# A change to a kernel

A Trainium2 kernel in raw Bass. Each change is traced through the code before it is run; then its result is given, and at the end why.

## The inputs

From the reference program:

~~~python
kernel_name = 'mk_audio_tower_d4_tok_audfeat512_r4_a65d64'
~~~

The reference program's inputs, by name, type and shape:

~~~text
x: float32 [4, 750, 23]
L0_tok_W: float32 [128, 115]
L0_tok_b: float32 [128]
L0_tok_gamma: float32 [128]
L0_tok_beta: float32 [128]
L0_attn_w_q: float32 [128, 512]
L0_attn_w_k: float32 [128, 512]
L0_attn_w_v: float32 [128, 512]
L0_attn_w_out: float32 [512, 128]
L0_attn_b_out: float32 [128]
L0_ffn_Ws: float32 [128, 8]
L0_ffn_bs: float32 [8]
L0_ffn_W1: float32 [8, 128, 512]
L0_ffn_b1: float32 [8, 512]
L0_ffn_W2: float32 [8, 512, 128]
L0_ffn_b2: float32 [8, 128]
L1_attn_W_qkv: float32 [128, 384]
L1_attn_b_qkv: float32 [384]
L1_attn_W_proj: float32 [128, 128]
L1_attn_b_proj: float32 [128]
L1_ffn_expert_weights: float32 [1024, 2]
L1_ffn_expert_indices: int32 [1024, 2]
L1_ffn_w1: float32 [8, 128, 512]
L1_ffn_w2: float32 [8, 512, 128]
L2_attn_Wqkv: float32 [128, 256]
L2_attn_bqkv: float32 [256]
L2_attn_Wv: float32 [128, 2048]
L2_attn_bv: float32 [2048]
L2_attn_Wo: float32 [2048, 128]
L2_attn_bo: float32 [128]
L2_attn_lq1: float32 [16]
L2_attn_lk1: float32 [16]
L2_attn_lq2: float32 [16]
L2_attn_lk2: float32 [16]
L2_ffn_router_w: float32 [16, 128]
L2_ffn_router_b: float32 [16]
L2_ffn_w1: float32 [16, 512, 128]
L2_ffn_b1: float32 [16, 512]
L2_ffn_w2: float32 [16, 128, 512]
L2_ffn_b2: float32 [16, 128]
L3_attn_W_qk: float32 [128, 128]
L3_attn_W_v: float32 [128, 128]
L3_attn_b_v: float32 [128]
L3_ffn_rc_w1: float32 [128, 128, 3]
L3_ffn_rc_b1: float32 [128]
L3_ffn_rc_w2: float32 [10, 128, 3]
L3_ffn_rc_b2: float32 [10]
L3_ffn_sh_w1: float32 [512, 128, 9]
L3_ffn_sh_b1: float32 [512]
L3_ffn_sh_w2: float32 [128, 512, 1]
L3_ffn_sh_b2: float32 [128]
L3_ffn_e_w1: float32 [10, 128, 512]
L3_ffn_e_b1: float32 [10, 512]
L3_ffn_e_w2: float32 [10, 512, 128]
L3_ffn_e_b2: float32 [10, 128]
L3_ffn_ln_g: float32 [128]
L3_ffn_ln_b: float32 [128]
~~~

## The kernel

This version passes the check below. Parts that the changes do not touch are left out, as marked.

~~~python
import math
from contextlib import ExitStack
import concourse.bass as bass
from concourse import mybir
F32 = mybir.dt.float32
F16 = mybir.dt.float16
BF16 = mybir.dt.bfloat16
I32 = mybir.dt.int32
U32 = mybir.dt.uint32
ALU = mybir.AluOpType
ACT = mybir.ActivationFunctionType
AX = mybir.AxisListType
P = 128
B, T_IN, D_IN, CTX = 4, 750, 23, 5
T = T_IN - CTX + 1
NT = 6
TP = NT * P
NTT = B * NT
LAST = T - (NT - 1) * P
HALF = 3 * P
SC = T // 2
HALO = 32
XW = HALO + TP + HALO
H0, DH0 = 8, 64
H1, DH1, WIN = 8, 16, 192
NF = 4
# ... lines 27 to 65 left out
MIXES = [Mix("L0", 8, 1, NTT, B * T), Mix("L1", 8, 2, 9, 1024),
         Mix("L2", 16, 2, NTT, B * T), Mix("L3", 10, 2, NTT, B * T)]
MID = B * TP // 2
MAXB = max(m.blocks for m in MIXES)
GB = 4
XG = 4
class Ring:
    def __init__(self, nc, ctx, name, shape):
        self.t = ctx.enter_context(nc.psum_tensor(name, shape, F32))
        self.full = ctx.enter_context(nc.semaphore(name + "_full"))
        self.free = ctx.enter_context(nc.semaphore(name + "_free"))
        self.fills = 0
def build(nc, a, xs_dram, ys_dram, out):
    ctx = ExitStack()
    with ctx:
        def sb(name, shape, dt=F32):
            return ctx.enter_context(nc.sbuf_tensor(name, shape, dt))
        def sem(name):
            return ctx.enter_context(nc.semaphore(name))
        wide = [Ring(nc, ctx, f"wide{i}", [P, 2, 512]) for i in range(2)]
# ... lines 86 to 88 left out
        xn = sb("xn", [P, NTT, P])
        xT = sb("xT", [P, B, XW])
# ... lines 91 to 94 left out
        before = sb("before", [P, P])
# ... lines 96 to 101 left out
        nhalf = sb("nhalf", [P, NT])
        WSHAPES = {
            "tokW": [CTX * D_IN, P], "tokv": [P, 3],
            "wq": [P, H0 * DH0], "wk": [P, H0 * DH0], "wv": [P, H0 * DH0], "wo": [P, NF, P],
            "bo": [1, P],
            "Ws0": [P, 8], "bs0": [8, 1], "b2_0": [8, P],
            "wqkv1": [P, 3 * P], "bqk1": [P, 2], "bv1": [1, P], "wp1": [P, P], "bp1": [1, P],
            "wqk2": [P, 2 * P], "bqk2": [P, 2], "wvT2": [P, 16, P], "bv2": [P, 16],
            "wo2": [P, 16, P], "bo2": [1, P], "lam": [P, 4, 16],
            "rw2": [P, 16], "rb2": [16, 1], "b2_2": [16, P],
            "wqk3": [P, P], "wv3": [P, P], "bv3": [1, P],
            "rc1": [P, 3, P], "rcb1": [P, 1], "rc2": [P, 3, 10], "rcb2": [10, 1],
# ... lines 114 to 120 stand in the diff
            v = shared[:, used[0]:used[0] + n]
            used[0] += n
            assert used[0] <= AREA
            if len(dims) == 2:
                v = v.rearrange("p (a b) -> p a b", a=dims[0])
            if len(dims) == 3:
                v = v.rearrange("p (a b c) -> p a b c", a=dims[0], b=dims[1])
            return v
# ... lines 129 to 137 left out
        lgT = sb("lgT", [16, TP])
# ... lines 139 to 144 left out
        gw = sb("gw", [P, NTT, 2])
# ... lines 146 to 152 left out
        used[0] = 0
# ... lines 154 to 164 left out
        used[0] = 2 * 4096
        wmask = part(3 * WIN, 3, WIN)
        used[0] = 0
# ... lines 168 to 174 left out
        used[0] = masks_end
# ... lines 176 to 179 left out
        used[0] = 0
# ... lines 181 to 185 left out
        wvo, bvo = part(P), part(P)
        used[0] = 0
# ... lines 188 to 190 left out
        rel = part(TP)
        used[0] = 0
# ... lines 193 to 195 left out
        used[0] -= NT * (P + MAXB)
        w1c = part(2 * 4 * P, 2, 4 * P)
        e3, r3 = part(2 * NF * P, 2, NF, P), part(NF * P, NF, P)
        ge_end = shared[:, used[0] - 1536:used[0] - 1536 + MAXB * 16]
        sent, pre = part(NTT * 16), part(NTT * 16)
        used[0] -= 2 * NTT * 16
        yo = part(XG * P, XG, P)
        used[0] += 2 * NTT * 16 - XG * P
        ysent = part(2 * NTT * 16)
        used[0] -= 2 * NTT * 16
        gT = part(2 * 4 * P, 2, 4 * P)
        bsum, bpre, bb = part(4 * 16, 4, 16), part(5 * 16, 5, 16), part(4 * 16, 4, 16)
        scan = part(2 * 32, 2, 32)
        nblk, bstart, blk_e = part(16), part(16), part(MAXB)
        pos = part(2 * NTT)
        slot_f, blk_f = sb("slot_f", [P, 2 * NTT], F16), sb("blk_f", [P, 2 * NTT], F16)
        bias = part(NF * MAXB, NF, MAXB)
        biasm = part(NF * MAXB, NF, MAXB)
        xg, xgT = part(XG * P, XG, P), part(2 * P, 2, P)
# ... lines 215 to 222 stand in the diff
        idx = sb("idx", [P, MAXB], I32)
        used[0] = AREA - 2 * NTT * P
        yg = part(2 * NTT * P, 2, NTT, P)
        zt = yg[:, 0]
        loaded = {k: sem("ld_" + k) for k in
                  ("patch", "tok", "attn0", "mix0", "attn1", "mix1", "attn2", "mix2", "attn3", "mix3")}
        experts_in = {m.name: sem("experts_in_" + m.name) for m in MIXES}
        b1_in = {k: sem("b1_in_" + k) for k in ("L0", "L2", "L3")}
        xs_out = sem("xs_out")
        xg_in = [sem(f"xg_in{i}") for i in range(XG)]
        ys_out = [sem(f"ys_out{i}") for i in range(XG)]
        yg_in = {(m.name, b, k): sem(f"yg_in_{m.name}_{b}_{k}") for m in MIXES for b in range(B) for k in range(m.k)}
        combined = sem("combined")
        idx_ready = sem("idx_ready")
        gates_ready = sem("gates_ready")
# ... lines 238 to 243 stand in the diff
        var_ready = sem("var_ready")
        xn_ready = sem("xn_ready")
        v_step = sem("v_step")
        v_to_pe = sem("v_to_pe")
        probs_ready = sem("probs_ready")
        elu_ready = sem("elu_ready")
        max_ready = sem("max_ready")
        exp_ready = sem("exp_ready")
        parts_ready = sem("parts_ready")
        bq8_ready = sem("bq8_ready")
        heads_ready = sem("heads_ready")
        v1_ready = sem("v1_ready")
        tables_clear = sem("tables_clear")
        stage_done = sem("stage_done")
        out_done = sem("out_done")
        fill_of = {}
        parts_at = {}
        free_of = {}
# ... lines 262 to 264 left out
        load_list = (
            group("patch", [(patches[k * D_IN + lo:k * D_IN + hi, :, :], xd[lo:hi, :, k:k + T])
# ... lines 267 to 297 left out
        def _(pe):
            v_n = [0]
            def opened(ring):
                if ring.fills:
                    pe.wait_ge(ring.free, ring.fills)
            def filled(ring, ins, key=None):
                ins.then_inc(ring.full, 1)
                ring.fills += 1
                fill_of[key] = (ring.full, ring.fills)
                free_of[key] = (ring.free, ring.fills)
            def taken(ring):
                pe.wait_ge(ring.free, ring.fills)
            def moved(*key):
                pe.wait_ge(*free_of[key])
# ... lines 312 to 314 left out
            def mm(o, l, r, start=True, stop=True):
                return pe.matmul(o, l, r, start=start, stop=stop)
# ... lines 317 to 352 left out
            def xs(b, t0, n):
                return xT[:, b, HALO + t0:HALO + t0 + n]
# ... lines 355 to 479 left out
            def invert(m, beside=lambda i: None):
                opened(accs[1])
                todo = chunks(m)
                for i, (k, tiles) in enumerate(todo):
                    from_dve()
                    for j in range(len(tiles)):
                        last = i == len(todo) - 1 and j == len(tiles) - 1
                        ins = mm(accs[1].t[:, 0:m.blocks], slot_hot[:, i % 2, j, :], blk_hot[:, i % 2, j, 0:m.blocks],
                                 i == 0 and j == 0, last)
                    if i < len(todo) - 1:
                        ins.then_inc(table_used, 1)
                        beside(i)
                filled(accs[1], ins, (m.name, "idx"))
# ... lines 493 to 510 left out
            def expert_blocks(m, b2=None):
# ... lines 512 to 772 left out
            norm_turn("F3", B - 1)
            for b in range(B):
                turned("F3", b)
            for b in range(B):
                ring = wide[b % 2]
                opened(ring)
                for half in range(2):
                    for k in range(3):
                        ins = mm(ring.t[:, half, 0:HALF], W["rc1"][:, k, :], xs(b, half * HALF + k - 1, HALF), k == 0, k == 2)
                filled(ring, ins, ("rc1", b))
            taken(wide[0])
            taken(wide[1])
            for b in range(B):
                for half in range(2):
                    opened(turn[half])
                    for k in range(3):
                        ins = mm(turn[half].t[0:10, 0:HALF], W["rc2"][:, k, :],
# ... lines 790 to 835 stand in the diff
                if g == "mix1":
                    sp.wait_ge(tables_clear, 1)
                sp.dma_start(dst, src).then_inc(loaded[g], 16)
            ys_n = [0] * XG
            def experts(m, which):
                for e in which:
                    o = weights(m)[:, e, :]
                    sp.dma_start(o[:, 0:4 * P], a[m.name + "w1"][e]).then_inc(experts_in[m.name], 16)
                    sp.dma_start(o[:, 4 * P:].rearrange("p (c n) -> p c n", c=NF),
# ... lines 845 to 853 left out
            for i, m in enumerate(MIXES):
# ... lines 855 to 857 left out
                for b in seqs[i]:
# ... lines 859 to 861 left out
                    sp.dma_start(xs_dram[b * TP:(b + 1) * TP, :].rearrange("(j p) d -> p j d", p=P),
                                 xn[:, b * NT:(b + 1) * NT, :]).then_inc(xs_out, 16)
                if B - 1 not in seqs[i]:
                    after_attention(i, m)
                for j in range(m.blocks):
                    sp.wait_ge(*free_of[m.name, "down", j])
                    sp.dma_start(ys_dram[j * P:(j + 1) * P, :], yo[:, j % XG, :]).then_inc(ys_out[j % XG], 16)
            for b in range(B):
# ... lines 870 to 872 left out
                sp.dma_start(out[b, (NT - 1) * P:T, :], h[0:LAST, b * NT + NT - 1, :]).then_inc(out_done, 16)
            sp.wait_ge(out_done, 32 * B)
        @block.gpsimd
        def _(pl):
            n = [0]
            def step(ins):
                n[0] += 1
                ins.then_inc(pool_step, 1)
                pl.wait_ge(pool_step, n[0])
# ... lines 882 to 929 left out
            def gather_blocks(m):
# ... lines 931 to 933 left out
                for j in range(m.blocks):
                    if j >= XG:
                        pl.wait_ge(*fill_of[m.name, "xt", j - XG])
                    pl.indirect_dma_start(xg[:, j % XG, :], None, xs_dram,
                                          bass.IndirectOffsetOnAxis(ap=idx[:, j:j + 1].bitcast(U32), axis=0),
                                          bounds_check=B * TP - 1, oob_is_err=False).then_inc(xg_in[j % XG], 16)
# ... lines 940 to 944 left out
            def gather_results(m, b):
                for k in range(m.k):
                    for g in batch_tiles(m, b):
                        pl.indirect_dma_start(yg[:, k + 2 - m.k, g, :], None, ys_dram[0:m.blocks * P, :],
                                              bass.IndirectOffsetOnAxis(ap=pos_i[:, k, g:g + 1].bitcast(U32), axis=0),
                                              bounds_check=m.blocks * P - 1, oob_is_err=False)\
                          .then_inc(yg_in[m.name, b, k], 16)
            def rsqrt():
                rn[0] += 1
                pl.wait_ge(var_ready, rn[0])
                pl.tensor_tensor(rstd[:, :], ve[:, :], nhalf[:, :], ALU.pow).then_inc(rstd_ready, 1)
            def value_parts(b):
                for q in range(3):
                    pl.wait_ge(*free_of["A1v", b, q])
                    r = v1r[0:96, q, :].rearrange("p (s h d) -> p s h d", s=4, h=H1)
                    step(pl.tensor_copy(v1[b % 2][0:96, q, :, :, 1, :], r))
                    step(pl.tensor_tensor(r, r, v1[b % 2][0:96, q, :, :, 1, :], ALU.subtract))
                    ins = pl.tensor_copy(v1[b % 2][0:96, q, :, :, 2, :], r)
                ins.then_inc(v1_ready, 1)
            def norms(layer):
                m = MIXES[layer - 1]
                if layer:
                    results_out(m)
                    gather_results(m, 0)
                for what, b in NORMS:
                    if what[1] == str(layer):
                        rsqrt()
                        if layer == 3 and (what, b) == ("A3", 0):
                            step(pl.iota(rel[:, :], pattern=[[1, TP]], base=-(NT - 1) * P, channel_multiplier=-1,
                                     allow_small_or_imprecise_dtypes=True))
                            step(pl.tensor_scalar(rel[:, :], rel[:, :], 0.5, None, ALU.mult))
                            pl.affine_select(out=rel[:, :], in_=rel[:, :], compare_op=ALU.is_ge, fill=NEG,
                                         base=(NT - 1) * P, pattern=[[-1, TP]], channel_multiplier=1).then_inc(consts_ready, 1)
                        if layer and what[0] == "A" and b + 1 < B:
# ... lines 979 to 984 stand in the diff
            pl.wait_ge(stage_done, 3)
            pl.memset(k1[:, :], 0.0).then_inc(consts_ready, 1)
# ... lines 987 to 1001 stand in the diff
            max_n = [0]
            def evac(ring, key, dst, src, func=ACT.Copy, last=True, **kw):
                act.wait_ge(*fill_of[key])
                ins = act.activation(dst, src, func, **kw)
                if last:
                    ins.then_inc(ring.free, 1)
            def norm_turn(stage, b):
                for half in range(2):
                    n = HALF if half == 0 else T - HALF
                    evac(turn[half], (stage, "norm", b, half),
                         xT[:, b, HALO + half * HALF:HALO + half * HALF + n], turn[half].t[:, 0:n])
            def logits(stage, q):
                m = MIXES[int(stage[1])]
                bias = W[{"L0": "bs0", "L2": "rb2", "L3": "rcb2"}[m.name]]
                for half in range(2):
                    evac(turn[half], (stage, "lgT", q, half), lgT[0:m.experts, half * HALF:(half + 1) * HALF],
                         turn[half].t[0:m.experts, 0:HALF], ACT.Identity, bias=bias[:, 0:1])
# ... lines 1019 to 1066 left out
            def gate_rows(m, s):
                q, ring = s - GB, turn[(s + 1) % 2]
                if 0 <= q < NTT // 4:
                    if q >= 2:
                        act.wait_ge(*fill_of[m.name, "gb", q - 2])
# ... lines 1072 to 1075 left out
            def expert_blocks(m):
                for j in range(m.blocks):
                    if j >= 3:
                        act.wait_ge(*fill_of[m.name, "down", j - 3])
                    if m.name == "L1":
                        evac(wide[j % 2], (m.name, "up", j), flat(hidb[:, j % 3, :, :]), wide[j % 2].t[:, 0, :], ACT.Gelu)
                        continue
                    for c in range(NF):
                        evac(wide[j % 2], (m.name, "up", j), hidb[:, j % 3, c, :],
                             wide[j % 2].t[:, 0, c * P:(c + 1) * P], ACT.Gelu, last=c == NF - 1,
                             bias=bias[:, c, j:j + 1])
                    gate_rows(m, j + 1)
# ... lines 1088 to 1096 left out
            def rounded(key, dst, src):
                act.wait_ge(*fill_of[key])
                act.activation(dst, src, ACT.Copy).then_inc(parts_ready, 1)
                part_n[0] += 1
                part_of[key] = part_n[0]
            def project1(b):
                act.wait_ge(*fill_of["A1qk", b, 0])
                for hd in range(H1):
                    if hd == H1 - 1:
                        act.wait_ge(heads_ready, b + 1)
                    ins = act.activation(qm[:, hd, HALF:TP], wide[0].t[:, 1, 0:HALF], ACT.Identity,
                                         scale=hmask[:, hd:hd + 1], bias=bq8[:, hd:hd + 1])
                ins.then_inc(wide[0].free, 1)
# ... lines 1110 to 1119 left out
            for s in range(NTT + 4):
                side_turns("A1", None, s)
                for i in range(2):
                    if 2 <= s < NTT + 2:
                        b, t = divmod(s - 2, NT)
                        if s >= 4:
                            act.wait_ge(*fill_of[("O1", *divmod(s - 4, NT))])
# ... lines 1127 to 1130 left out
                    if s < NTT:
                        b, t = divmod(s, NT)
                        from_max()
                        for j in range(4):
                            hd = 4 * i + j
                            evac(wide[i], ("S1", b, t, i), s1[:, t % 2, hd, :],
                                 wide[i].t[:, j // 2, (j % 2) * WIN:(j % 2 + 1) * WIN], ACT.Exp, last=j == 3,
                                 bias=nm[:, t % 2, hd:hd + 1], accum_out=ssum[:, t % 2, hd:hd + 1])
# ... lines 1139 to 1181 left out
            for s in range(NTT + 3):
                if 2 <= s < NTT + 2:
                    b, t = divmod(s - 2, NT)
                    n = min(3, t + 1)
                    evac(turn[0], ("T3", b, t, 0), flat(pT3[:, t % 2, 0:n, :]), turn[0].t[:, 0:n * P])
                if s < NTT:
# ... lines 1188 to 1190 left out
                    act.activation(p3[:, t % 3, 0:n], s3[:, t % 2, 0:n], ACT.Exp, bias=nm[:, t % 2, 0:1],
# ... lines 1192 to 1196 left out
            norm_turn("F3", B - 1)
            act.wait_ge(stage_done, 8)
            act.wait_ge(consts_ready, 6)
            for b in range(B):
                for half in range(2):
                    n = HALF if half == 0 else T - HALF
                    evac(wide[b % 2], ("rc1", b), rcT[:, b, HALO + half * HALF:HALO + half * HALF + n],
                         wide[b % 2].t[:, half, 0:n], ACT.Gelu, last=half == 1, bias=W["rcb1"][:, 0:1])
# ... lines 1205 to 1216 stand in the diff
                act.wait_ge(ys_out[j % XG], 16 * ys_n[j % XG])
                ys_n[j % XG] += 1
                evac(accs[j % 2], ("L3", "down", j), yo[:, j % XG, :], accs[j % 2].t[:, 0:P])
            w3 = weights(MIXES[3])
            act.wait_ge(experts_in["L3"], 32 * MIXES[3].experts)
            for s in range(MIXES[3].blocks + 1):
                if s < MIXES[3].blocks:
                    e = act.value_load(blk_e_i[0:1, s:s + 1], min_val=0, max_val=MIXES[3].experts - 1)
                    if s >= 2:
                        act.wait_ge(*fill_of["L3", "up", s - 2])
                    act.activation(w1c[:, s % 2, :], w3[:, bass.ds(e, 1), 0:4 * P].rearrange("p a c -> p (a c)"),
                                   ACT.Copy).then_inc(w1_ready, 1)
                    evac(turn[s % 2], ("L3", "xt", s), xgT[:, s % 2, :], turn[s % 2].t[:, 0:P])
# ... lines 1230 to 1232 left out
                act.wait_ge(*fill_of["L3", "up", j])
                if j >= 2:
                    act.wait_ge(elu_ready, j - 1)
                for c in range(NF):
                    ins = act.activation(e3[:, j % 2, c, :], wide[j % 2].t[:, 0, c * P:(c + 1) * P], ACT.Exp,
                                         bias=bias[:, c, j:j + 1])
                ins.then_inc(exp_ready, 1)
                if j >= 2:
                    result(j - 2)
# ... lines 1242 to 1249 stand in the diff
            def step(ins):
                steps[0] += 1
                ins.then_inc(v_step, 1)
            def settle():
                dve.wait_ge(v_step, steps[0])
            def then(ins):
                step(ins)
# ... lines 1257 to 1262 left out
            def see(*key):
                dve.wait_ge(*fill_of[key])
            def moved(*key):
                dve.wait_ge(*free_of[key])
# ... lines 1267 to 1278 left out
            def norm_stats(b, src=None):
                src = h if src is None else src
                for t in range(NT):
                    ins = dve.bn_stats(st[:, t, :], src[:, b * NT + t, :])
                then(ins)
                for t in range(NT):
                    ins = dve.bn_aggr(mv[:, t, :], st[:, t, :])
                then(ins)
                dve.tensor_scalar(ve[:, :], mv[:, :, 1], EPS, None, ALU.add).then_inc(var_ready, 1)
            def norm_result(b, src=None, dst=None):
                src = h if src is None else src
                rsqrt_var()
                for t in range(NT):
                    ins = dve.tensor_scalar((xn if dst is None else dst)[:, b * NT + t, :], src[:, b * NT + t, :],
                                            mv[:, t, 0:1], rstd[:, t:t + 1], ALU.subtract, ALU.mult)
                    if dst is None and t % 3 == 2:
                        ins.then_inc(xn_ready, 1)
                if dst is not None:
                    then(ins)
            def norm(b, src=None, dst=None):
                norm_stats(b, src)
                norm_result(b, src, dst)
            def logits(stage, q):
                E, tiles = MIXES[int(stage[1])].experts, range(q * NT, (q + 1) * NT)
                see(stage, "lg", q)
                dve.tensor_copy(lg[:, q * NT:(q + 1) * NT, 0:E],
                                turn[0].t[:, 0:NT * E].rearrange("p (a c) -> p a c", a=NT)).then_inc(turn[0].free, 1)
# ... lines 1306 to 1330 left out
            def add_tiles(acc, g, n, ring, key, src):
                see(*key)
                dve.tensor_tensor(acc[:, g:g + n, :], src, acc[:, g:g + n, :], ALU.add).then_inc(ring.free, 1)
# ... lines 1334 to 1343 left out
            dve.tensor_scalar(ve[:, 0:1], mv0[:, 1:2], EPS, None, ALU.add).then_inc(var_ready, 1)
# ... lines 1345 to 1350 left out
            for b in range(B):
                see("tokT", b, 1)
                dve.tensor_copy(flat(h[:, b * NT + 3:b * NT + 6, :]), turn[1].t[:, 0:HALF]).then_inc(turn[1].free, 1)
# ... lines 1354 to 1362 left out
            dve.memset(p0[:, :, :, T:TP], 0.0).then_inc(stage_done, 1)
            dve.wait_ge(consts_ready, 3)
            for b in range(B):
                see("A0v", b, 1)
                dve.tensor_copy(v0[:, 2:4, :], wide[1].t[:, :, :]).then_inc(wide[1].free, 1)
                for c in range(NF):
                    see("A0k", b, c)
                    ring = wide[(c + 1) % 2]
                    dve.tensor_copy(halves(kT[:, c, :]), ring.t[:, :, 0:HALF]).then_inc(ring.free, 1)
                N = NT * PAIRS
                def probs_turned(u, q):
                    ring = turn[(3 * u + q) % 2]
                    see("T0", b, u, q)
                    dve.tensor_copy(flat(pT0[:, u % 2, 4 * q:4 * q + 4, :]), ring.t[:, :]).then_inc(ring.free, 1)
                for s in range(N + 4):
                    if s >= 6 and (s - 6) % PAIRS == 0:
# ... lines 1379 to 1381 left out
                        dve.tensor_tensor(flat(oT0[:, :, :]), accs[t % 2].t[:, :], rT0[:, :], ALU.mult)\
                           .then_inc(accs[t % 2].free, 1)
# ... lines 1384 to 1424 left out
            def softmax_gates(m):
# ... lines 1426 to 1434 left out
                times(gates, gates, gw[:, :, 1], E).then_inc(gates_ready, 1)
# ... lines 1436 to 1441 left out
            def slots(m):
# ... lines 1443 to 1471 left out
                dve.tensor_tensor(pre[:, 0:NTT * E], pre[:, 0:NTT * E], wide[0].t[:, 0, 0:NTT * E], ALU.add)\
                   .then_inc(wide[0].free, 1)
# ... lines 1474 to 1505 left out
            def invert(m):
                todo = chunks(m)
                for i, (k, tiles) in enumerate(todo):
                    n, c0 = len(tiles), k * NTT + tiles[0]
                    if i >= 2:
                        dve.wait_ge(table_used, table_n[0] + i - 1)
                    dve.tensor_tensor(slot_hot[:, i % 2, 0:n, :], lane16[:, :].unsqueeze(1).to_broadcast([P, n, P]),
                                      over(slot_f[:, c0:c0 + n], [P, n, P]), ALU.is_equal)
                    o = blk_hot[:, i % 2, 0:n, 0:m.blocks]
                    then(dve.tensor_tensor(o, lane16[:, 0:m.blocks].unsqueeze(1).to_broadcast([P, n, m.blocks]),
                                           over(blk_f[:, c0:c0 + n], [P, n, m.blocks]), ALU.is_equal))
                    to_pe(dve.tensor_tensor(o, o, over(tok_id[:, tiles[0]:tiles[0] + n], [P, n, m.blocks]), ALU.mult))
                table_n[0] += len(todo) - 1
                if m.name != "L1":
                    see(m.name, "bias")
                    dve.tensor_copy(bias[:, :, 0:m.blocks],
                                    accs[0].t[:, 0:NF * m.blocks].rearrange("p (c j) -> p c j", c=NF))\
                       .then_inc(accs[0].free, 1)
                if m.name == "L3":
                    moved(m.name, "bias")
                    step(dve.tensor_scalar(biasm[:, :, 0:m.blocks], bias[:, :, 0:m.blocks], -1.0, None, ALU.add))
                see(m.name, "idx")
                dve.tensor_scalar(idx[:, 0:m.blocks], accs[1].t[:, 0:m.blocks], float(MID), None, ALU.add)\
                   .then_inc(accs[1].free, 1)
                moved(m.name, "idx")
                dve.memset(nm[:, :, :], 0.0).then_inc(idx_ready, 1)
                idx_n[0] += 1
            ys_n = [0] * XG
            def expert_blocks(m, acc=None):
                w = weights(m)
                dve.wait_ge(idx_ready, idx_n[0])
                dve.wait_ge(experts_in[m.name], 32 * m.experts)
                for s in range(m.blocks + 3):
                    if s < m.blocks:
                        if m.name != "L3":
                            e = dve.value_load(blk_e_i[0:1, s:s + 1], min_val=0, max_val=m.experts - 1)
                            if s >= 2:
                                see(m.name, "up", s - 2)
                            dve.tensor_copy(w1c[:, s % 2, :], w[:, bass.ds(e, 1), 0:4 * P].rearrange("p a c -> p (a c)"))\
                               .then_inc(w1_ready, 1)
                            see(m.name, "xt", s)
                            dve.tensor_copy(xgT[:, s % 2, :], turn[s % 2].t[:, 0:P]).then_inc(turn[s % 2].free, 1)
                    if m.name == "L3" and 1 <= s < m.blocks + 1:
                        j = s - 1
                        from_exp()
                        if j >= 1:
                            dve.wait_ge(elu_ready, j)
                        for c in range(NF):
                            ins = dve.tensor_scalar(r3[:, c, :], wide[j % 2].t[:, 0, c * P:(c + 1) * P],
                                                    biasm[:, c, j:j + 1], -1.0, ALU.add, ALU.max)
                        ins.then_inc(wide[j % 2].free, 1)
                        moved(m.name, "up", j)
                        if j >= 3:
                            see(m.name, "down", j - 3)
                        dve.scalar_tensor_tensor(out=flat(hidb[:, j % 3, :, :]), in0=flat(e3[:, j % 2, :, :]),
                                                 scalar=1.0, in1=flat(r3[:, :, :]), op0=ALU.min,
                                                 op1=ALU.add).then_inc(elu_ready, 1)
                    if s >= 3 and m.name != "L3":
                        j = s - 3
                        see(m.name, "down", j)
                        if ys_n[j % XG]:
                            dve.wait_ge(ys_out[j % XG], 16 * ys_n[j % XG])
                        ys_n[j % XG] += 1
                        dve.tensor_copy(yo[:, j % XG, :], accs[j % 2].t[:, 0:P]).then_inc(accs[j % 2].free, 1)
                    if acc is not None:
                        gate_bias(acc, m, s)
                moved(m.name, "down", m.blocks - 2)
                moved(m.name, "down", m.blocks - 1)
            def combine(m, b, acc, weight):
                tiles = batch_tiles(m, b)
                if not len(tiles):
                    return
                for k in range(m.k):
                    dve.wait_ge(yg_in[m.name, b, k], 16 * len(tiles))
                    for g in tiles:
                        if k == 1:
                            dve.wait_ge(combined, comb_n[0] + 1 - len(tiles))
                        dve.scalar_tensor_tensor(out=acc[:, g, :], in0=yg[:, k + 2 - m.k, g, :], scalar=weight[:, g, k:k + 1],
                                                 in1=acc[:, g, :], op0=ALU.mult, op1=ALU.add).then_inc(combined, 1)
                        comb_n[0] += 1
                dve.wait_ge(combined, comb_n[0])
# ... lines 1587 to 1611 left out
            def project1(b):
# ... lines 1613 to 1619 left out
                for q in range(3):
                    dve.wait_ge(parts_ready, parts_at["A1v", b, q])
                    dve.tensor_tensor(v1r[0:96, q, :].rearrange("p (s h d) -> p s h d", s=4, h=H1),
                                      accs[q % 2].t[0:96, :].rearrange("p (s h d) -> p s h d", s=4, h=H1),
                                      v1[b % 2][0:96, q, :, :, 0, :], ALU.subtract).then_inc(accs[q % 2].free, 1)
            def rest1(b, t, q):
                dve.wait_ge(parts_ready, parts_at["T1", b, t, q])
                dve.tensor_tensor(flat(pT1r[0:96, t % 2, 4 * q:4 * q + 4, :]), turn[q % 2].t[0:96, :],
                                  flat(pT1[0:96, t % 2, 4 * q:4 * q + 4, :]), ALU.subtract)\
                   .then_inc(turn[q % 2].free, 1)
# ... lines 1630 to 1632 left out
            for s in range(NTT + 4):
# ... lines 1634 to 1648 left out
                if 3 <= s < NTT + 3:
# ... lines 1650 to 1654 left out
                    dve.tensor_tensor(heads, heads, over(rs1[:, (s - 3) % 4, :], [P, H1, DH1]), ALU.mult)\
                       .then_inc(accs[0].free, 1)
# ... lines 1657 to 1682 left out
            dve.tensor_reduce(lamv[:, 0:2], W["lam"][:, 0:4:2, :], AX.X, ALU.add).then_inc(max_ready, 1)
# ... lines 1684 to 1686 left out
            def project2(b):
                see("A2qk", b, 0)
                dve.tensor_scalar(halves(qk2[:, b % 2, 0, :]), wide[0].t[:, :, 0:HALF], W["bqk2"][:, 0:1], 0.25,
                                  ALU.add, ALU.mult).then_inc(wide[0].free, 1)
                see("A2v", b, 1)
                dve.tensor_copy(flat(v2[:, b % 2, 3:6, :]), accs[1].t[:, 0:HALF]).then_inc(accs[1].free, 1)
# ... lines 1693 to 1695 left out
            for s in range(NTT + 3):
# ... lines 1697 to 1702 left out
                if 2 <= s < NTT + 2:
                    b, t = divmod(s - 2, NT)
                    see("T2", b, t, 1)
                    dve.tensor_copy(flat(pT2[:, t % 2, 3:6, :]), turn[1].t[:, 0:HALF]).then_inc(turn[1].free, 1)
# ... lines 1707 to 1729 left out
            def project3(b):
                see("A3v", b, 1)
                dve.tensor_copy(flat(v3[:, b % 2, 3:6, :]), accs[1].t[:, 0:HALF]).then_inc(accs[1].free, 1)
# ... lines 1733 to 1736 left out
            for s in range(NTT + 3):
# ... lines 1738 to 1740 left out
                if s < NTT:
# ... lines 1742 to 1752 left out
                    ins.then_inc(wide[t % 2].free, 1)
# ... lines 1754 to 1756 left out
                if s >= 3:
                    b, t = divmod(s - 3, NT)
                    see("O3", b, t)
                    dve.scalar_tensor_tensor(out=h[:, b * NT + t, :], in0=accs[t % 2].t[:, 0:P],
                                             scalar=rs1[:, (s - 3) % 4, 0:1], in1=h[:, b * NT + t, :],
                                             op0=ALU.mult, op1=ALU.add).then_inc(accs[t % 2].free, 1)
                if 2 <= s < NTT + 2 and (s - 2) % NT >= 3:
                    b, t = divmod(s - 2, NT)
                    see("T3", b, t, 1)
                    dve.tensor_copy(flat(pT3[:, t % 2, 3:t + 1, :]), turn[1].t[:, 0:(t - 2) * P])\
                       .then_inc(turn[1].free, 1)
# ... lines 1768 to 1774 left out
            norm(B - 1)
            m = MIXES[3]
            for b in range(B):
                logits("F3", b)
            settle()
            dve.tensor_tensor(gw[:, :, 1], m8[:, :, 1], m8[:, :, 0], ALU.subtract).then_inc(max_ready, 1)
# ... lines 1781 to 1783 left out
            then(dve.tensor_scalar(gw[:, :, 0], gw[:, :, 1], 1.0, None, ALU.add))
            then(dve.reciprocal(gw[:, :, 0], gw[:, :, 0]))
            then(dve.tensor_tensor(gw[:, :, 1], gw[:, :, 1], gw[:, :, 0], ALU.mult))
            step(times(gates, oneh[:, 0], gw[:, :, 0], 10))
            then(times(ex, oneh[:, 1], gw[:, :, 1], 10))
            dve.tensor_tensor(gates[:, :, 0:10], gates[:, :, 0:10], ex[:, :, 0:10], ALU.add).then_inc(gates_ready, 1)
            slots(m)
            dve.wait_ge(xs_out, 16 * sum(len(q) for q in seqs))
# ... lines 1792 to 1817 stand in the diff
    from concourse import mybir as _mybir
    from concourse.bass_utils import run_bass_kernel_spmd as _run
    x = {k: _np.asarray(v) for k, v in inputs.items()}
    def cols(v, n=1):
        return v.reshape(n, -1).T
    qkv = x["L1_attn_b_qkv"]
    lay = {
        "x": x["x"].transpose(0, 2, 1),
        "tokW": x["L0_tok_W"].T,
        "tokv": _np.stack([x["L0_tok_b"], x["L0_tok_gamma"], x["L0_tok_beta"]], axis=1),
        "wq": x["L0_attn_w_q"], "wk": x["L0_attn_w_k"], "wv": x["L0_attn_w_v"],
        "wo": x["L0_attn_w_out"].reshape(4, 128, 128).transpose(1, 0, 2),
# ... lines 1830 to 1833 left out
        "wqkv1": x["L1_attn_W_qkv"], "bqk1": cols(qkv[:256], 2), "bv1": qkv[None, 256:],
# ... lines 1835 to 1838 left out
        "wvT2": x["L2_attn_Wv"].T.reshape(16, 128, 128).transpose(1, 0, 2),
        "bv2": cols(x["L2_attn_bv"], 16),
        "wo2": x["L2_attn_Wo"].reshape(16, 128, 128).transpose(1, 0, 2),
# ... lines 1842 to 1863 left out
    xs = nc.dram_tensor("xs", (B * TP, P), _mybir.dt.float32, kind="Internal").ap()
# ... lines 1865 to 1868 left out
~~~

## The check

Each version is built for the chip and then run in the instruction-level simulator with its race detector on. The run must end, and the outputs must be finite and agree with the reference within bounds. A version can fail by a data race, a semaphore race, a deadlock, NaN or inf, wrong values, a read of memory that it has not written, or a refusal by the build. The simulator fills memory that was never written with NaN and refuses most reads of bytes that still belong to an earlier tile.

## Change 1, to the kernel above

~~~diff
--- before.py
+++ after.py
@@ -114,7 +114,13 @@
             "sh1": [P, 9, 4 * P], "shb1": [P, NF], "sh2": [P, NF, P], "shb2": [1, P],
             "b2_3": [10, P], "lng": [P, P], "lnb": [P, P],
         }
-        W = {k: sb("w_" + k, s) for k, s in WSHAPES.items()}
+        W = {k: sb("w_" + k, s) for k, s in WSHAPES.items() if k not in ("wq", "wk", "wv", "wo", "wvT2", "wo2")}
+        attn0_w, attn2_w = sb("attn0_w", [P, 4 * 4 * P]), sb("attn2_w", [P, 32 * P])
+        for i, k in enumerate(("wq", "wk", "wv")):
+            W[k] = attn0_w[:, 4 * i * P:4 * (i + 1) * P]
+        W["wo"] = attn0_w[:, 12 * P:16 * P].rearrange("p (a c) -> p a c", a=NF)
+        W["wvT2"] = attn2_w[:, 0:16 * P].rearrange("p (a c) -> p a c", a=16)
+        W["wo2"] = attn2_w[:, 16 * P:32 * P].rearrange("p (a c) -> p a c", a=16)
         shared = sb("shared", [P, AREA])
         used = [0]
         def part(n, *dims):
@@ -215,8 +221,17 @@
         hidb = part(3 * NF * P, 3, NF, P)
         assert used[0] <= MIXES[2].base, used[0]
         used[0] -= 3 * NF * P
-        hid = part(2 * NF * HALF, 2, NF, HALF)
+        hid = part(NF * TP, NF, TP)
+        rc_at = used[0]
         rcT = part(B * XW, B, XW)
+        used[0] = rc_at
+        DW = T + 8
+        sh_sum = attn2_w[:, 0:12 * P].rearrange("p (g n) -> p g n", g=3)
+        sh_dif = attn2_w[:, 12 * P:24 * P].rearrange("p (g n) -> p g n", g=3)
+        xw = [[attn0_w[:, 0:DW], attn0_w[:, DW:2 * DW], attn2_w[:, 24 * P:24 * P + DW]],
+              [part(DW), part(DW), part(DW)]]
+        m23, mdif = part(4 * SC, 2, 2, SC), part(2 * SC, 2, SC)
+        m4 = [attn0_w[:, 2 * DW:2 * DW + SC], W["wqkv1"][:, 0:SC]]
         assert used[0] <= MIXES[3].base, used[0]
         nblk_i, slot_i, blk_i = sb("nblk_i", [P, 16], I32), sb("slot_i", [P, 2 * NTT], I32), sb("blk_i", [P, 2 * NTT], I32)
         blk_e_i = sb("blk_e_i", [P, MAXB], I32)
@@ -238,6 +253,11 @@
         table_used = sem("table_used")
         w1_ready = sem("w1_ready")
         final_ready = sem("final_ready")
+        xw_ready = sem("xw_ready")
+        shw_ready = sem("shw_ready")
+        mid_parts = sem("mid_parts")
+        pair_sums = sem("pair_sums")
+        hid_ready = sem("hid_ready")
         consts_ready = sem("consts_ready")
         pool_step = sem("pool_step")
         rstd_ready = sem("rstd_ready")
@@ -790,46 +810,54 @@
                                  rcT[:, b, HALO + half * HALF + k - 1:HALO + half * HALF + k - 1 + HALF], k == 0, k == 2)
                     filled(turn[half], ins, ("F3", "lgT", b, half))
                 logits_turn("F3", b)
-            def shared_piece(g, c):
+            def shared_phase(b, c, ph):
+                if c == 0 and ph == 0:
+                    pe.wait_ge(xw_ready, b + 1)
+                if b == 0 and c == 0 and ph == 0:
+                    pe.wait_ge(shw_ready, 1)
+                diff, plus, minus = xw[b % 2]
+                opened(wide[ph])
+                for x in range(2):
+                    for g in range(3):
+                        w, data, n0 = ((sh_sum[:, g, :], plus, 3 * g), (sh_dif[:, g, :], minus, 3 * g),
+                                       (W["sh1"][:, 3 * g, :], diff, 3 * g),
+                                       (W["sh1"][:, 3 * g + 2, :], diff, 3 * g + 1))[2 * ph + x]
+                        ins = mm(wide[ph].t[:, x, 0:SC], w[:, c * P:(c + 1) * P], data[:, n0:n0 + T - 1:2], g == 0, g == 2)
+                filled(wide[ph], ins, ("sh", b, c, ph))
+            def shared_up(b, units):
+                for c in units:
+                    for ph in range(2):
+                        shared_phase(b, c, ph)
+            def shared_down(g):
                 b, half = divmod(g, 2)
-                pair, f = divmod(c, 2)
-                if f == 0:
-                    opened(wide[pair])
-                for k in range(9):
-                    ins = mm(wide[pair].t[:, f, 0:HALF], W["sh1"][:, k, c * P:(c + 1) * P],
-                             xs(b, half * HALF + k - 4, HALF), k == 0, k == 8)
-                if f == 1:
-                    filled(wide[pair], ins, ("sh", g, pair))
-            def shared_up(g):
-                for c in range(NF):
-                    shared_piece(g, c)
-            def shared_down(g):
-                moved("sh", g, 0)
-                moved("sh", g, 1)
+                pe.wait_ge(hid_ready, NF * (b + 1))
                 ring = accs[(g + 1) % 2]
                 opened(ring)
                 for j in range(3):
                     o = ring.t[:, j * P:(j + 1) * P]
                     for c in range(NF):
-                        mm(o, hid[:, g % 2, c, j * P:(j + 1) * P], W["sh2"][:, c, :], c == 0, False)
+                        mm(o, hid[:, c, (3 * half + j) * P:(3 * half + j + 1) * P], W["sh2"][:, c, :], c == 0, False)
                     ins = mm(o, ones[:, :], W["shb2"][:, :], False, True)
                 filled(ring, ins, ("shy", g))
-            shared_up(0)
+            shared_up(0, (0, 1))
             ranks(MIXES[3])
-            shared_up(1)
+            shared_up(0, (2, 3))
+            shared_phase(1, 0, 0)
             shared_down(0)
+            shared_down(1)
             block_bias(MIXES[3])
-            invert(MIXES[3], lambda i: shared_piece(2, i) if i < NF else None)
-            shared_down(1)
-            shared_up(3)
+            invert(MIXES[3], lambda i: shared_phase(1, (i + 1) // 2, (i + 1) % 2))
             shared_down(2)
             shared_down(3)
             expert_blocks(MIXES[3], W["b2_3"])
-            for g in (4, 5, 6, 7, 8):
-                if g < 8:
-                    shared_up(g)
-                if g > 4:
-                    shared_down(g - 1)
+            shared_up(2, range(NF))
+            shared_phase(3, 0, 0)
+            shared_down(4)
+            shared_down(5)
+            shared_phase(3, 0, 1)
+            shared_up(3, range(1, NF))
+            shared_down(6)
+            shared_down(7)
         @block.sync
         def _(sp):
             for g, dst, src in load_list:
@@ -979,6 +1007,37 @@
                             gather_results(m, b + 1)
                         for q in {("A1", 0): (0,), ("A1", 1): (1,), ("F1", 0): (2,), ("F1", 1): (3,)}.get((what, b), ()):
                             value_parts(q)
+            def shared_weights():
+                pl.wait_ge(*fill_of["bvo",])
+                for g in range(3):
+                    step(pl.tensor_tensor(sh_sum[:, g, :], W["sh1"][:, 3 * g, :], W["sh1"][:, 3 * g + 2, :], ALU.add))
+                    step(pl.tensor_tensor(sh_dif[:, g, :], sh_sum[:, g, :], W["sh1"][:, 3 * g + 1, :], ALU.subtract))
+                    step(pl.tensor_tensor(sh_sum[:, g, :], sh_sum[:, g, :], W["sh1"][:, 3 * g + 1, :], ALU.add))
+                pl.memset(nhalf[:, :], -0.5).then_inc(shw_ready, 1)
+            def shared_inputs(b):
+                x0, (diff, plus, minus) = HALO - 4, xw[b % 2]
+                if b == 1:
+                    pl.wait_ge(*fill_of["F3", "lgT", B - 1, 1])
+                if b >= 2:
+                    pl.wait_ge(*fill_of["sh", b - 2, NF - 1, 1])
+                for half in range(2):
+                    pl.wait_ge(*free_of["F3", "norm", b, half])
+                pl.tensor_tensor(diff, xT[:, b, x0:x0 + DW], xT[:, b, x0 + 2:x0 + 2 + DW], ALU.subtract)
+                pl.tensor_tensor(plus, xT[:, b, x0 + 1:x0 + 1 + DW], xT[:, b, x0 + 2:x0 + 2 + DW], ALU.add)
+                pl.tensor_tensor(minus, xT[:, b, x0 + 2:x0 + 2 + DW], xT[:, b, x0 + 1:x0 + 1 + DW], ALU.subtract)\
+                  .then_inc(xw_ready, 1)
+            def pair_sum(b, c):
+                n = NF * b + c
+                k = n % 2
+                pl.wait_ge(*free_of["sh", b, c, 0])
+                if n >= 2:
+                    pl.wait_ge(hid_ready, n - 1)
+                pl.tensor_tensor(mdif[:, k, :], m23[:, k, 0, :], m23[:, k, 1, :], ALU.subtract)
+                pl.tensor_tensor(m23[:, k, 0, :], m23[:, k, 0, :], m23[:, k, 1, :], ALU.add).then_inc(mid_parts, 1)
+                pl.wait_ge(mid_parts, n + 1)
+                pl.wait_ge(*free_of["sh", b, c, 1])
+                pl.tensor_tensor(m23[:, k, 0, :], m23[:, k, 0, :], m23[:, k, 1, :], ALU.add)
+                pl.tensor_tensor(mdif[:, k, :], mdif[:, k, :], m4[k], ALU.subtract).then_inc(pair_sums, 1)
             rsqrt()
             norms(0)
             gather_blocks(MIXES[0])
@@ -987,15 +1046,28 @@
             norms(1)
             gather_blocks(MIXES[1])
             norms(2)
+            shared_weights()
             gather_blocks(MIXES[2])
             pl.wait_ge(stage_done, 7)
             norms(3)
             pl.wait_ge(stage_done, 8)
+            pl.memset(hid[:, :, T:TP], 0.0)
             pl.memset(rcT[:, :, :], 0.0).then_inc(consts_ready, 1)
+            shared_inputs(0)
+            shared_inputs(1)
+            for c in range(NF):
+                pair_sum(0, c)
+            shared_inputs(2)
+            for c in range(NF):
+                pair_sum(1, c)
             gather_blocks(MIXES[3])
             results_out(MIXES[3])
-            for b in range(B):
-                gather_results(MIXES[3], b)
+            gather_results(MIXES[3], 0)
+            gather_results(MIXES[3], 1)
+            shared_inputs(3)
+            for b in range(B):
+                if b >= 2:
+                    gather_results(MIXES[3], b)
                 rsqrt()
         @block.scalar
         def _(act):
@@ -1205,12 +1277,32 @@
             for b in range(B):
                 logits("F3", b)
             softmax_exp(gw[:, :, 1])
-            def shared_rows(g):
-                for c in range(NF):
-                    evac(wide[c // 2], ("sh", g, c // 2), hid[:, g % 2, c, :], wide[c // 2].t[:, c % 2, 0:HALF],
-                         ACT.Silu, last=c % 2 == 1, bias=W["shb1"][:, c:c + 1])
-            for g in range(4):
-                shared_rows(g)
+            def half_products(n):
+                (b, c), k = divmod(n, NF), n % 2
+                act.wait_ge(*fill_of["sh", b, c, 0])
+                act.activation(m23[:, k, 0, :], wide[0].t[:, 0, 0:SC], ACT.Copy, scale=0.5)
+                act.activation(m23[:, k, 1, :], wide[0].t[:, 1, 0:SC], ACT.Copy, scale=0.5).then_inc(wide[0].free, 1)
+            def outer_products(n):
+                (b, c), k = divmod(n, NF), n % 2
+                act.wait_ge(*fill_of["sh", b, c, 1])
+                act.activation(m4[k], wide[1].t[:, 1, 0:SC], ACT.Copy)
+                act.wait_ge(mid_parts, n + 1)
+                act.activation(m23[:, k, 1, :], wide[1].t[:, 0, 0:SC], ACT.Copy).then_inc(wide[1].free, 1)
+            def shared_rows(n):
+                (b, c), k = divmod(n, NF), n % 2
+                if b and c == 0:
+                    act.wait_ge(*fill_of["shy", 2 * b - 1])
+                act.activation(hid[:, c, 0:T:2], m23[:, k, 0, :], ACT.Silu, bias=W["shb1"][:, c:c + 1])
+                act.activation(hid[:, c, 1:T:2], mdif[:, k, :], ACT.Silu, bias=W["shb1"][:, c:c + 1])\
+                   .then_inc(hid_ready, 1)
+            for n in range(2 * NF + 1):
+                if n < 2 * NF:
+                    half_products(n)
+                if n:
+                    act.wait_ge(pair_sums, n)
+                    shared_rows(n - 1)
+                if n < 2 * NF:
+                    outer_products(n)
             act.wait_ge(idx_ready, 4)
             ys_n = [len([j for m in MIXES[:3] for j in range(m.blocks) if j % XG == i]) for i in range(XG)]
             def result(j):
@@ -1242,8 +1334,14 @@
                 gate_rows(MIXES[3], s)
             result(MIXES[3].blocks - 2)
             result(MIXES[3].blocks - 1)
-            for g in range(4, 8):
-                shared_rows(g)
+            for n in range(2 * NF, 4 * NF + 1):
+                if n < 4 * NF:
+                    b, c = divmod(n, NF)
+                    act.wait_ge(*fill_of["sh", b, c, 0])
+                    act.activation(m23[:, n % 2, 0, :], wide[0].t[:, 0, 0:SC], ACT.Copy, scale=0.5).then_inc(mid_parts, 1)
+                if n > 2 * NF:
+                    act.wait_ge(*free_of["sh", *divmod(n - 1, NF), 1])
+                    shared_rows(n - 1)
         @block.vector
         def _(dve):
             steps, v_c, var_c, exp_c = [0], [0], [0], [0]
@@ -1792,26 +1890,73 @@
             def shared_sum(g):
                 add_tiles(xn, 3 * g, 3, accs[(g + 1) % 2], ("shy", g),
                           accs[(g + 1) % 2].t[:, 0:HALF].rearrange("p (a c) -> p a c", a=3))
-            shared_sum(0)
-            invert(m)
-            for g in range(1, 4):
-                shared_sum(g)
-            for g in range(4):
-                moved("shy", g)
-            expert_blocks(m, xn)
-            for b in range(B):
-                if b >= 2:
-                    for g in (2 * b, 2 * b + 1):
-                        shared_sum(g)
-                    for g in (2 * b, 2 * b + 1):
-                        moved("shy", g)
-                combine(m, b, xn, gw)
-                norm(b, xn, zt)
+            def pair_mid(n):
+                (b, c), k = divmod(n, NF), n % 2
+                dve.wait_ge(mid_parts, n + 1)
+                dve.wait_ge(hid_ready, n - 1)
+                dve.scalar_tensor_tensor(out=mdif[:, k, :], in0=wide[0].t[:, 1, 0:SC], scalar=-0.5, in1=m23[:, k, 0, :],
+                                         op0=ALU.mult, op1=ALU.add)
+                dve.scalar_tensor_tensor(out=m23[:, k, 0, :], in0=wide[0].t[:, 1, 0:SC], scalar=0.5, in1=m23[:, k, 0, :],
+                                         op0=ALU.mult, op1=ALU.add).then_inc(wide[0].free, 1)
+            def pair_outer(n):
+                (b, c), k = divmod(n, NF), n % 2
+                moved("sh", b, c, 0)
+                see("sh", b, c, 1)
+                dve.tensor_tensor(m23[:, k, 0, :], wide[1].t[:, 0, 0:SC], m23[:, k, 0, :], ALU.add)
+                dve.tensor_tensor(mdif[:, k, :], mdif[:, k, :], wide[1].t[:, 1, 0:SC], ALU.subtract)\
+                   .then_inc(wide[1].free, 1)
+            def final_scale(b):
                 z = zt[:, b * NT:(b + 1) * NT, :]
                 then(dve.tensor_tensor(z, z, W["lng"][:, :].unsqueeze(1).to_broadcast([P, NT, P]), ALU.mult))
                 then(dve.tensor_tensor(z, z, W["lnb"][:, :].unsqueeze(1).to_broadcast([P, NT, P]), ALU.add))
                 dve.tensor_tensor(h[:, b * NT:(b + 1) * NT, :], h[:, b * NT:(b + 1) * NT, :], z, ALU.add)\
                    .then_inc(final_ready, 1)
+            shared_sum(0)
+            shared_sum(1)
+            invert(m)
+            shared_sum(2)
+            shared_sum(3)
+            for g in range(4):
+                moved("shy", g)
+            expert_blocks(m, xn)
+            for n in (8, 9):
+                pair_mid(n)
+                pair_outer(n)
+            pair_mid(10)
+            combine(m, 0, xn, gw)
+            pair_outer(10)
+            norm_stats(0, xn)
+            pair_mid(11)
+            norm_result(0, xn, zt)
+            pair_outer(11)
+            final_scale(0)
+            pair_mid(12)
+            shared_sum(4)
+            shared_sum(5)
+            pair_outer(12)
+            combine(m, 1, xn, gw)
+            pair_mid(13)
+            norm_stats(1, xn)
+            pair_outer(13)
+            norm_result(1, xn, zt)
+            pair_mid(14)
+            final_scale(1)
+            pair_outer(14)
+            for g in (4, 5):
+                moved("shy", g)
+            combine(m, 2, xn, gw)
+            pair_mid(15)
+            norm_stats(2, xn)
+            pair_outer(15)
+            norm_result(2, xn, zt)
+            final_scale(2)
+            shared_sum(6)
+            shared_sum(7)
+            for g in (6, 7):
+                moved("shy", g)
+            combine(m, 3, xn, gw)
+            norm(3, xn, zt)
+            final_scale(3)
 def kernel(**inputs):
     import numpy as _np
     import concourse.bacc as _bacc
~~~

### Trace

1. Hunks in order.
- Weights: `wq`, `wk`, `wv`, `wo` become views of `attn0_w` (2048 floats); `wvT2`, `wo2` become views of `attn2_w` (4096).
- Areas: `hid` becomes `[NF, TP]`. `rcT` is overlaid by `xw[1]`, `m23`, `mdif`. `sh_sum`, `sh_dif`, `xw[0]`, `m4` reuse old weights.
- Five semaphores: `xw_ready`, `shw_ready`, `mid_parts`, `pair_sums`, `hid_ready`.
- PE: the nine-tap convolution becomes phases on `wide[0]` and `wide[1]`; `shared_down` reads the new `hid`.
- Pool: `shared_weights`, `shared_inputs`, `pair_sum`, a memset of the `hid` tail, results gathered in a new order.
- Act: product copies and `shared_rows(n)` in two loops.
- Vector: `pair_mid`, `pair_outer`, an interleaved tail.

2. Arithmetic. T=746, SC=373, DW=754. Output 2i and group g use d_j = x[2i+3g-4+j]. With `x0 = HALO - 4`, `diff[n]` is d0-d2 at n=2i+3g and d1-d3 one later; `plus` is d1+d2 and `minus` d2-d1. Even output: 0.5(m2+m3)+m1. Odd: 0.5(m2-m3)-m4. `pair_sum` forms exactly these, and `pair_mid` and `pair_outer` together form them, with `scalar=-0.5` and `scalar=0.5` in `pair_mid`. The weights are g0+g2+g1 and g0+g2-g1. The identity holds.

3. Bounds. `n0:n0+T-1:2` has 373 elements; the largest n0 is 7, last index 751 < 754. The `xT` read ends at 28+2+754 = 784 ≤ 832. `hid[:, c, 1:T:2]` also has 373. Each `x` has its own 2 KiB bank, with `g == 0` opening and `g == 2` closing.

4. Space. The two weight tensors equal the six removed. `hid` stays 3072 floats. From `rc_at`: 3·754 + 1492 + 746 = 4500 against 3328 before. With hidb ending at u ≤ L2's base, the end is u-1536+3072+4500 = u+6036. Experts take 1024 floats each; if the bases count back from `AREA`, L3's base is 6144 after L2's, and 6036 fits. The definition of `base` is left out. In `attn0_w`: 1508+373 = 1881 ≤ 2048. In `attn2_w`: 3072+754 = 3826 ≤ 4096. `m4[1]` takes 373 of 384.

5. Are old weights overwritten while read? Pool waits `fill_of["bvo",]` before writing `attn2_w`. PE matmuls complete in order, so earlier reads of `wvT2` are done if bvo is the later group; those lines are left out. The attention-0 and -1 weights are stages old.

6. Is `rcT` still read when overlaid? `shared_inputs(1)` waits `fill_of["F3", "lgT", B - 1, 1]`, the last rc2 matmul. `m23` is first written after the fill ("sh",0,0,0), later on PE. Both close.

7. `hid` shares its start with `hidb`. For b=0,1 vector waits `moved("shy", g)` for g<4 before the experts. For b=2 act has evacuated the last down result before `shared_rows(8)`. Expert data spoils the zeroed tail of c=0,1, but those columns make only rows 746..767, which `h[0:LAST, ...]` excludes; values stay finite.

8. First act loop. n=0: half products; pool subtracts, adds, `mid_parts`=1; act copies m4 and m1 and frees wide[1]; pool makes `pair_sums`=1. n=1: half products, then `pair_sums` ≥ 1, row 0. n=2 reuses slot 0 after row 0, and pool waits `hid_ready` ≥ 1 before `mdif`. n=8: only row 7. Pool's last `mid_parts` is 8.

9. PE against it. Two units, `ranks`, two units, then phase (1,0,0) before `shared_down(0)`, which needs `hid_ready` 4. Row 3 is in act's n=4, after half product 4, whose fill is already issued. Row 4 waits `fill_of["shy", 1]`, both readers of b=0. Vector sums 0 and 1 before `invert`, so accs[0] and accs[1] open for bias and idx. `beside` must issue seven phases, i=0..6, so eight chunks are needed: 48 tiles in sixes. `chunks` is left out; the old guard `if i < NF` shows only that more than four calls were expected.

10. Tail loop. n=8: act copies and makes `mid_parts` 9, ordered after pool's eight by `pair_sums` 8. `pair_mid(8)` waits 9, reads the other bank and frees wide[0]; `pair_outer` waits `moved("sh", b, c, 0)`, so its read-after-write is ordered. n=12: phase (3,0,0) precedes `shared_down(4)`, which needs `hid_ready` 12; row 11 comes after copy 12 and `pair_outer(11)`. Row 12 waits shy 5. n=16: row 15 gives 16, opening downs 6 and 7. No cycle.

11. Pool tail: gathers 0 and 1, `shared_inputs(3)`, rsqrt 0, rsqrt 1, gather 2. Vector reaches `norm_stats(0)` and `norm_stats(1)` before `combine(m, 2, ...)`. `xw_ready` 4 depends on no rsqrt. `pair_mid(11)` between stats and result leaves `mv` and `rstd` untouched. Closes.

12. Is `sh1` loaded when `shared_weights` reads it? Pool prints no wait on `loaded`. Which group holds `sh1`, and the earlier waits in omitted lines 882 to 929, are left out. This stays open.

13. `pl.memset(nhalf[:, :], -0.5).then_inc(shw_ready, 1)` is followed by `rsqrt()` reading `nhalf` in `norms(3)`, with no printed pool wait on it. Both use the same partitions, and the Trainium skill's GPSIMD page says each Q7 core finishes its share of one instruction before starting the next; its warning concerns partitions of a different core. The bytes are unchanged anyway. A strict detector might still object; parts of `gather_blocks` and `results_out` are left out.

14. In `shared_inputs` only the third operation increments. Each core works its shares in order, and completion takes all eight cores, so the increment covers all three. In `pair_sum` the `mid_parts` wait orders the in-place reuse.

15. Weighing. Arithmetic, slots, PSUM rings and wait cycles all close. The open points are the unseen load wait for `sh1` and the `nhalf` rewrite, either of which would be a data race. The riskiest new access, the overlay of `rcT` by `xw[1]`, is closed by `pl.wait_ge(*fill_of["F3", "lgT", B - 1, 1])`. The forecast is a pass, with a race as the main alternative.

Verdict before the run: it passes the check (chance of passing: 64 in 100).

### Result

The version failed with a data race.

~~~text
RaceCondition: Single-core race (core 0)
READ(nhalf) without proper synchronization with prior op WRITE(nhalf) which is Pool instruction #204, but this READ is only synchronized with Pool instructions through #203.
Prior Instruction I-18640 :  PL Memset wait:S[pool_step]>=61 out=[dt.float32@nhalf_set:[[6, 128], [1, 6]]] mode=Const constant=3204448256  update:S[shw_ready]++1
Current Instruction I-18929 :  PL TensorTensor wait:S[var_ready]>=24 out=[dt.float32@rstd_set:[[6, 128], [1, 6]]] in=[dt.float32@ve_set:[[6, 128], [1, 6]], dt.float32@nhalf_set:[[6, 128], [1, 6]]] op=AluOpType.pow  update:S[rstd_ready]++1
  Fil
~~~

## Trying a fix

Step 13 found this fault: Pool Memset #204 writes `nhalf` and raises `shw_ready`, while the `pow` read in I-18929 waits only for `var_ready` and is ordered through #203. A repair must make Pool wait for `shw_ready` 1 before the next `rsqrt()`; the message's tail is cut.

~~~diff
--- before.py
+++ after.py
@@ -1015,4 +1015,5 @@
                     step(pl.tensor_tensor(sh_sum[:, g, :], sh_sum[:, g, :], W["sh1"][:, 3 * g + 1, :], ALU.add))
                 pl.memset(nhalf[:, :], -0.5).then_inc(shw_ready, 1)
+                pl.wait_ge(shw_ready, 1)
             def shared_inputs(b):
                 x0, (diff, plus, minus) = HALO - 4, xw[b % 2]
~~~

The new wait counts the memset's own increment, so every later Pool read of `nhalf` follows its completed write. The increment precedes the wait on the same queue and needs nothing after it, so no cycle arises; no space or count changes. The remaining risk is a later race that this one hid, among the overlays of `rcT`, `m23` and `attn0_w`, or the chunk count in `invert`. The printed waits appear to order them, which favours a pass. Chance of passing: 77 in 100.

The patched version failed with a data race.

~~~text
RaceCondition: Single-core race (core 0)
WRITE(shared) without proper synchronization with prior op READ(shared) which is Activation instruction #1356, but this WRITE is only synchronized with Activation instructions through #1355.
Prior Instruction I-22678 : ACT Activation wait:S[pair_sums]>=1 out=[dt.float32@shared_set+6542:[[24576, 128], [2, 373]]] in=[dt.float32@shared_set+11876:[[24576, 128], [1, 373]], dt.float32@w_shb1_set:[[4, 128], [1, 1]], 1, 0] func=ActivationFunctionType.Silu 
Current Instruction I-22685 : ACT Activation wait:S[wide0_full]>=262 out=[dt.float32@shared_set+11876:[[24576, 128], [1, 373]]] in=[dt.float32@wide0_set:[[1024, 128], [1, 373]], 0, 0.5, 0] func=ActivationFunctionType.Copy 
~~~

### A second try, on top of the first

The `nhalf` race is gone; another that it hid now shows. Activation #1356, `shared_rows(0)`, reads `m23[:, 0, 0, :]` at 11876. I-22685, the first copy of `half_products(2)`, overwrites those bytes after waiting only for the PE fill `wide0_full` 262, which orders Activation through #1355, the copy that freed `wide[0]` for unit 1. Change 1 reuses the slot without waiting for its own row. Row n-2 raises `hid_ready` to n-1, so the copy of unit n must wait for n-1. The copy in the tail loop has the same slip. In `pair_mid`, the first operation also reads `m23` before the second overwrites it with no wait between them; `then` orders that pair.

~~~diff
--- before.py
+++ after.py
@@ -1282,4 +1282,6 @@
                 (b, c), k = divmod(n, NF), n % 2
                 act.wait_ge(*fill_of["sh", b, c, 0])
+                if n >= 2:
+                    act.wait_ge(hid_ready, n - 1)
                 act.activation(m23[:, k, 0, :], wide[0].t[:, 0, 0:SC], ACT.Copy, scale=0.5)
                 act.activation(m23[:, k, 1, :], wide[0].t[:, 1, 0:SC], ACT.Copy, scale=0.5).then_inc(wide[0].free, 1)
@@ -1340,4 +1342,5 @@
                     b, c = divmod(n, NF)
                     act.wait_ge(*fill_of["sh", b, c, 0])
+                    act.wait_ge(hid_ready, n - 1)
                     act.activation(m23[:, n % 2, 0, :], wide[0].t[:, 0, 0:SC], ACT.Copy, scale=0.5).then_inc(mid_parts, 1)
                 if n > 2 * NF:
@@ -1896,6 +1899,6 @@
                 dve.wait_ge(mid_parts, n + 1)
                 dve.wait_ge(hid_ready, n - 1)
-                dve.scalar_tensor_tensor(out=mdif[:, k, :], in0=wide[0].t[:, 1, 0:SC], scalar=-0.5, in1=m23[:, k, 0, :],
-                                         op0=ALU.mult, op1=ALU.add)
+                then(dve.scalar_tensor_tensor(out=mdif[:, k, :], in0=wide[0].t[:, 1, 0:SC], scalar=-0.5, in1=m23[:, k, 0, :],
+                                              op0=ALU.mult, op1=ALU.add))
                 dve.scalar_tensor_tensor(out=m23[:, k, 0, :], in0=wide[0].t[:, 1, 0:SC], scalar=0.5, in1=m23[:, k, 0, :],
                                          op0=ALU.mult, op1=ALU.add).then_inc(wide[0].free, 1)
~~~

Row n-2 stands before the copy of unit n in Activation's own order, so the new waits add no cycle, and later rows are ordered after each wait. They cover the last reader of every reused `m23` slot. `then` adds one counted step on the Vector queue. Other reuses of `mdif`, `m4` and `hid` appear ordered by `pair_sums`, `hid_ready` and the `shy` fills. A further hidden race in the interleaved tail remains the main risk. Chance of passing: 70 in 100.

The patched version passed the check.

The run confirms that the waits for `shw_ready` and `hid_ready` together remove both reported races; it was not run on a chip. No run tested the tail-loop wait alone. The `then` in `pair_mid` likely over-orders: `pair_sum` keeps the same pair without a wait and passed. That `then` waits at all rests on left-out lines. The wait for `shw_ready` is not the only repair of the first race: the `nhalf` memset could go if another Pool instruction raised `shw_ready`, for which PE waits. That needs `nhalf` to hold -0.5 already, which rests on left-out lines.

## Why change 1 failed

In both messages the race detector asks that an access follow the completion, shown by a semaphore, of an earlier conflicting access on the same engine. The first message shows this for a read after a write on Pool, the second for a write after a read on Act. It did not object to every such pair: the rewrite of `m23` in `pair_sum` right after its read passed without a wait, and the printed lines do not show why.

Before the change, `shared_weights` and its write of `nhalf` did not exist, and Act wrote `hid` straight from PSUM, with no `m23` slot to reuse.

For `nhalf`, likely only the checker objects. Both operands are the full tensor from the same start partition, so each Q7 core reads what it wrote itself, and the memset likely rewrote the value already there. For `m23`, reader and writer stand in order in Act's one strict FIFO queue, with other activations between them; no run shows that a chip would overwrite the slot too early.

The trace in hindsight. Step 13 went wrong. It quoted the exact pair and noted "no printed pool wait on it", then set it aside because each core works in order and "The bytes are unchanged anyway". That argues about the chip, while the check runs a race detector that follows semaphores. The step granted that a strict detector might object, yet step 15 kept this as a mere open point and forecast a pass. The printed `step` helper, with `pl.wait_ge(pool_step, n[0])` after its increment, shows how this kernel orders dependent Pool operations, and the memset was the one compute instruction in `shared_weights` outside it.

Step 8 also went wrong: "slot 0 after row 0" rests on Act's issue order, with no completion wait quoted for `m23`. The second run reported exactly that reuse, so it fails the check by itself once `nhalf` is ordered. Step 10 passes over the same gap in the tail loop, and step 15 then says that slots close. The kernel's own `act.wait_ge(elu_ready, j - 1)` before `e3` is rewritten was a printed hint, though there the reader is on another engine; `dve.wait_ge(elu_ready, j)` before `r3` is rewritten guards a reader on the same engine.

The other suspicion, step 12's load of `sh1`, needed no fix: the patched version still reads `W["sh1"]` without a new wait, and it passed. The sums in steps 4 and 9 (4500, 6036, seven calls) recount correctly.

To carry over. When a Pool instruction is added merely to carry a semaphore increment, check what it writes and whether the next Pool reader of those bytes waits for its completion; rewriting the same value does not satisfy the race detector. When an engine reuses a buffer slot that it read itself, look for a wait that covers that read too; its own issue order may not satisfy the race detector.
